# A change to a kernel

A Trainium2 kernel in raw Bass. Each change is traced through the code before it is run; then its result is given, and at the end why.

## The inputs

The reference program's inputs, by name, type and shape:

~~~text
x: float32 [4, 256, 128]
ctx_1024: float32 [4, 64, 128]
g_xattn: float32 [2]
g_ffn: float32 [2]
L0_xattn_Wq: float32 [128, 128]
L0_xattn_bq: float32 [128]
L0_xattn_Wk: float32 [128, 128]
L0_xattn_bk: float32 [128]
L0_xattn_Wv: float32 [128, 128]
L0_xattn_bv: float32 [128]
L0_ffn_router_w: float32 [8, 128]
L0_ffn_w1: float32 [8, 256, 128]
L0_ffn_w2: float32 [8, 128, 256]
L1_xattn_Wq: float32 [128, 128]
L1_xattn_bq: float32 [128]
L1_xattn_Wk: float32 [128, 128]
L1_xattn_bk: float32 [128]
L1_xattn_Wv: float32 [128, 128]
L1_xattn_bv: float32 [128]
L1_xattn_Wp: float32 [128, 128]
L1_xattn_bp: float32 [128]
L1_ffn_w_gate: float32 [384, 128]
L1_ffn_w_up: float32 [384, 128]
L1_ffn_w_down: float32 [128, 384]
~~~

## The kernel

This version passes the check below. Parts that the changes do not touch are left out, as marked.

~~~python
import numpy as np
D = 128
BATCH, SEQ, CTX = 4, 256, 64
TOKENS = BATCH * SEQ
HALVES = 2
HT = TOKENS // HALVES
TILES = HT // D
BPH = BATCH // HALVES
TPB = SEQ // D
EXPERTS = 8
FC = 2
HEADS, HD = 16, 8
INTER = 384
IC = INTER // D
# ... lines 15 to 28 left out
ROW = {"bv0": 0, "bq1": 128, "bk1": 256, "bv1": 384, "bp1": 512, "g": 640}
ROW_COLS = 644
G_XATTN0, G_XATTN1, G_FFN0, G_FFN1 = 0, 1, 2, 3
def build(nc, x, packa, packb, rows, experts, lpbq, gates, out):
# ... lines 33 to 39 left out
    X = mybir.AxisListType.X
    ctx = ExitStack()
    with ctx:
        def sb(name, shape, dt=f32):
            return ctx.enter_context(nc.sbuf_tensor(name, shape, dt))
        def sem(name):
            return ctx.enter_context(nc.semaphore(name))
        bank = [ctx.enter_context(nc.psum_tensor(f"bank{i}", [128, 512], f32)) for i in range(8)]
        stream = sb("stream", [128, 3, TOKENS])
        xin, x2, x3 = (stream[:, k, :].rearrange("p (t d) -> p t d", d=D) for k in range(3))
# ... lines 50 to 59 left out
        def B(name):
            return pb[:, PB[name]:PB[name] + D]
        def R(name, n=D):
            return row[0:1, ROW[name]:ROW[name] + n]
        ident = sb("ident", [128, 128])
        ones = sb("ones", [128, 256])
        one32 = sb("one32", [128, 32])
# ... lines 67 to 72 stand in the diff
        kT = sb("kT", [128, BATCH * CTX])
        wqk = sb("wqk", [128, BATCH * CTX])
        v0 = sb("v0", [128, HALVES, D])
        k1 = sb("k1", [128, HALVES, D])
# ... lines 77 to 81 left out
        NUM, DEN = D, 2 * HEADS
# ... lines 83 to 87 left out
        rstd = sb("rstd", [128, HALVES, TILES])
        shift = sb("shift", [128, HALVES, TILES])
        xn = sb("xn", [128, 8, D])
        xT = sb("xT", [128, TOKENS])
# ... lines 92 to 113 left out
        NB = 4
# ... lines 115 to 121 left out
        h_hi, h_lo = buffers(high_parts, 0, NB), buffers(low_parts, 0, NB)
        w_hi, w_lo = buffers(we_hi, 0, EXPERTS), buffers(we_lo, 0, EXPERTS)
        def raw(e):
            return wexp[:, e * 512:(e + 1) * 512]
        ge, hm = buffers(hidden, 0, NB), buffers(hidden, NB, NB)
        yT = xT
        y0 = sb("y0", [128, TOKENS])
        qe, qn, qmax, inv, qeT, ao, aoT = [], [], [], [], [], [], []
        q_exp, q_soft = sb("q_exp", [128, TOKENS]), sb("q_soft", [128, TOKENS])
        gate_rows = (q_exp, q_soft)
# ... lines 132 to 141 left out
        late_rows = [t[:, :, :].rearrange("p t d -> p (t d)") for t in (xn, x4)]
# ... lines 143 to 147 left out
        wT = sb("wT", [128, 3 * IC, D])
        wT_hi = sb("wT_hi", [128, 3 * IC, D], f32r)
        wT_lo = sb("wT_lo", [128, 3 * IC, D], f32r)
# ... lines 151 to 185 left out
        x_in = [sem(f"x_in{h}") for h in range(HALVES)]
        exp_in = [sem(f"exp_in{k}") for k in range(2)]
        pa_in, pb_in, row_in, lpbq_in, out_done = map(
            sem, ("pa_in", "pb_in", "row_in", "lpbq_in", "out_done"))
        const_ready, const_late, number_ready, pool_step = map(
            sem, ("const_ready", "const_late", "number_ready", "pool_step"))
        dve_step, zero_ready, ident_ready = map(sem, ("dve_step", "zero_ready", "ident_ready"))
        kT_mm, kT_ready, v0_mm, v0_ready, g_mm, tg_ready = map(
            sem, ("kT_mm", "kT_ready", "v0_mm", "v0_ready", "g_mm", "tg_ready"))
        wqk_mm, wqk_ready, kv1_mm, k1_ready, k1_soft = map(
            sem, ("wqk_mm", "wqk_ready", "kv1_mm", "k1_ready", "k1_soft"))
        kv_mm, kv_raw_ready, kv_ready = map(sem, ("kv_mm", "kv_raw_ready", "kv_ready"))
        var_ready, rstd_ready, xn_ready, xT_mm, xT_ready = map(
            sem, ("var_ready", "rstd_ready", "xn_ready", "xT_mm", "xT_ready"))
        s_mm, s_sub, shift_ready, xn_act, pr_ready, prT_mm, prT_ready, pv_mm = map(
            sem, ("s_mm", "s_sub", "shift_ready", "xn_act", "pr_ready", "prT_mm", "prT_ready", "pv_mm"))
        xhi_ready, xlo_ready, rw_ready, lg_mm, lg_read, dm_ready, ex_ready = map(
            sem, ("xhi_ready", "xlo_ready", "rw_ready", "lg_mm", "lg_read", "dm_ready", "ex_ready"))
# ... lines 204 to 213 stand in the diff
        yT_ready, yN_mm, x3_ready = map(sem, ("yT_ready", "yN_mm", "x3_ready"))
        q_mm, q_sub, qe_ready, qeT_mm, qeT_ready, inv_ready, qn_ready = map(
            sem, ("q_mm", "q_sub", "qe_ready", "qeT_mm", "qeT_ready", "inv_ready", "qn_ready"))
        nd_mm, ao_ready, aoT_mm, aoT_ready, proj_mm, x4_ready = map(
            sem, ("nd_mm", "ao_ready", "aoT_mm", "aoT_ready", "proj_mm", "x4_ready"))
        x4T_mm, x4T_ready, wb_scale, wb_ready, wT_mm, wT_ready, wT_split = map(
            sem, ("x4T_mm", "x4T_ready", "wb_scale", "wb_ready", "wT_mm", "wT_ready", "wT_split"))
        amax_ready = {k: sem(f"amax_ready_{k}") for k in STG}
        gmax_ready = {k: sem(f"gmax_ready_{k}") for k in STG}
        mul_ready = {k: sem(f"mul_ready_{k}") for k in STG}
        xmax_mm, xmax_ready = map(sem, ("xmax_mm", "xmax_ready"))
        nx_ready, xq_ready, gu_mm, gu_ready, n3_ready = map(
# ... lines 226 to 250 stand in the diff
            return t[:, h * HT:(h + 1) * HT]
        def tiles(t, h):
            return t[:, h * TILES:(h + 1) * TILES, :]
        def by_head(t):
            return t[:, :].rearrange("p (a c) -> p a c", c=HD)
        block = ctx.enter_context(nc.Block())
        @block.sync
        def _(sp):
            xv = x.rearrange("b (t p) d -> p (b t) d", p=128)
            sp.dma_start(xin[:, 0:TILES, :], xv[:, 0:TILES, :]).then_inc(x_in[0], 16)
            sp.dma_start(pa[:, :], packa).then_inc(pa_in, 16)
            sp.dma_start(xin[:, TILES:, :], xv[:, TILES:, :]).then_inc(x_in[1], 16)
            sp.dma_start(pb[:, :], packb).then_inc(pb_in, 16)
            for k in range(2):
# ... lines 265 to 285 stand in the diff
            sp.wait_ge(out_done, 16 * HALVES)
        @block.gpsimd
        def _(pool):
# ... lines 289 to 293 left out
            def link(ins):
                pool.wait_ge(pool_step, step(ins))
            def rstd_of(n):
                pool.wait_ge(var_ready, n)
                h = (n - 1) % HALVES
                pool.tensor_tensor(rstd[:, h, :], var[:, h, :], neg_half[:, :], ALU.pow).then_inc(rstd_ready, 1)
# ... lines 300 to 326 left out
            for e in range(4, EXPERTS):
                low_weights(e)
            for b in range(BATCH):
# ... lines 330 to 339 stand in the diff
            for k in range(BPH):
                pool.wait_ge(kv_raw_ready, k + 1)
                for h in range(HALVES):
                    b = h * BPH + k
                    pool.tensor_tensor(kv[:, b, 0:D], kv_raw[:, k, h, 0:D],
                                       head_mask[:, :, :].rearrange("p a b -> p (a b)"), ALU.mult)
# ... lines 346 to 356 stand in the diff
                    pool.wait_ge(inv_ready, h * BPH + t // TPB + 1)
                    last = pool.tensor_tensor(by_head(qn[h])[:, t * HEADS:(t + 1) * HEADS, :],
                                              by_head(qe[h])[:, t * HEADS:(t + 1) * HEADS, :],
                                              r[:, t, :].unsqueeze(2).broadcast_to([128, HEADS, HD]), ALU.mult)
# ... lines 361 to 369 left out
        def _(act):
            def evac(dst, src, ready, n, done):
                act.wait_ge(ready, n)
                act.activation(dst, src, ACT.Copy).then_inc(done, 1)
            def normalise(src, n):
# ... lines 375 to 381 stand in the diff
                last.then_inc(xn_act, 1)
            def high_weights(e):
                cols = slice(0, 512 if split(e) else 256)
                act.wait_ge(exp_in[2 * e // EXPERTS], 16)
                act.activation(w_hi[e][:, cols], raw(e)[:, cols], ACT.Copy).then_inc(we_high, 1)
            act.dma_start(row[:, :], rows).then_inc(row_in, 16)
# ... lines 388 to 391 left out
            act.activation(wqk[:, :], bank[5][:, 0:256], ACT.Copy).then_inc(wqk_ready, 1)
# ... lines 393 to 411 left out
            normalise(x2, 3)
            prob_columns(1)
            act.wait_ge(k1_soft, 1)
# ... lines 415 to 433 stand in the diff
            def gate_columns(h):
# ... lines 435 to 441 stand in the diff
                k = slice(IC * c, IC * c + IC)
                act.activation(wT_hi[:, k, :], src, ACT.Copy)
# ... lines 444 to 458 stand in the diff
            gelu(6)
            gelu(7)
            first_expert(1)
            gate_columns(1)
            gelu(8)
# ... lines 464 to 486 stand in the diff
                evac(qeT[h], bank[4 + h][:, :], qeT_mm, h + 1, qeT_ready)
            for h in range(HALVES):
                evac(aoT[h], bank[4 + h][:, :], aoT_mm, h + 1, aoT_ready)
# ... lines 490 to 495 left out
            for h in range(HALVES):
                act.wait_ge(xT_mm, 7 + h)
                act.activation(half(nx, h), bank[6 + h][:, :], ACT.Copy, scale=mul["x"][:, :]).then_inc(xq_ready, 1)
# ... lines 499 to 503 left out
            for c in range(IC):
                act.activation(ng[:, c, :], gq[:, c, :], ACT.Copy, scale=mul["g"][:, :]).then_inc(ng_ready, 1)
# ... lines 506 to 509 left out
                if c > 0:
                    act.wait_ge(sg_ready, c + 1)
                    act.activation(sq[:, c, :], sg[:, c, :], ACT.Copy, scale=SIG_STEPS).then_inc(sq_ready, 1)
# ... lines 513 to 517 left out
            for c in range(1, IC):
                act.activation(n3[:, c, :], pg[:, c, :], ACT.Copy, scale=mul["p"][:, :]).then_inc(n3_ready, 1)
            act.wait_ge(mul_ready["o"], 1)
            for n in range(1, IC * HALVES):
# ... lines 522 to 524 left out
                if h == 1:
                    act.wait_ge(n4_ready, n)
                    act.activation(half(o_hi[:, c, :], h), half(n4[:, c, :], h), ACT.Copy).then_inc(ohi_ready, 1)
        @block.vector
        def _(dve):
# ... lines 530 to 534 left out
            def link(ins):
                dve.wait_ge(dve_step, step(ins))
            dve.memset(zero16[:, :], 0.0).then_inc(zero_ready, 1)
            step(dve.memset(ident[:, :], 0.0))
            link(dve.memset(one32[:, :], 1.0))
            link(dve.tensor_tensor_scan(col32[:, :], one32[:, :], one32[:, :], 0.0, ALU.add, ALU.mult))
            link(dve.transpose(prow32[:, :], col32[:, :]))
# ... lines 542 to 547 stand in the diff
                dve.wait_ge(dve_step, m)
                for t in range(TILES):
                    m = step(dve.bn_aggr(mv[:, h, t, :], stats[:, h, t, :]))
                dve.wait_ge(dve_step, m)
                dve.tensor_scalar(var[:, h, :], mv[:, h, :, 1], LN_EPS, None, ALU.add).then_inc(var_ready, 1)
            def rstd_of(n):
# ... lines 554 to 568 left out
                dve.scalar_tensor_tensor(out=rstd[:, h, :], in0=rs_q[:, :], scalar=5.0 * RS * RS, in1=y1_,
                                         op0=ALU.add, op1=ALU.mult).then_inc(rstd_ready, 1)
            def normalise(src, n):
                h = (n - 1) % HALVES
                dve.wait_ge(rstd_ready, n)
                dve.scalar_tensor_tensor(out=shift[:, h, :], in0=mv[:, h, :, 0], scalar=-1.0,
                                         in1=rstd[:, h, :], op0=ALU.mult, op1=ALU.mult).then_inc(shift_ready, 1)
                if n > 2:
                    dve.wait_ge(xT_mm, n - 2)
                for t in range(DVE_TILES[n]):
                    last = dve.tensor_scalar(xn[:, h * TILES + t, :], src[:, h * TILES + t, :],
                                             mv[:, h, t, 0:1], rstd[:, h, t:t + 1], ALU.subtract, ALU.mult)
                last.then_inc(xn_ready, 1)
# ... lines 582 to 585 left out
            def weight_scales():
                dve.wait_ge(lpbq_in, 16)
                link(dve.tensor_reduce(wb_max[:, :], wq4[:, :, :].rearrange("p c (b k) -> p (c b) k", k=QBLOCK),
                                       X, ALU.max, apply_absolute_value=True))
                link(dve.tensor_scalar(wb_s[:, :], wb_max[:, :], 1.0 / WQMAX, QMIN_SCALE, ALU.mult, ALU.max))
                step(dve.reciprocal(wb_r[:, :], wb_s[:, :]))
            def weight_rounds():
                dve.wait_ge(dve_step, steps[0])
                dve.tensor_tensor(wb_n[:, :, :], blocks(wq4), over_block(wb_r), ALU.mult).then_inc(wb_scale, 1)
# ... lines 595 to 647 left out
            def gates_of(h, n):
# ... lines 649 to 658 left out
                dve.tensor_tensor(gate, top1, top2, ALU.add).then_inc(gate_ready, 1)
# ... lines 660 to 662 left out
            def keys_less_max():
                dve.wait_ge(k1_ready, 1)
                link(dve.tensor_reduce(k1max[:, :], keys_by_head(k1), X, ALU.max))
                dve.tensor_tensor(keys_by_head(k1), keys_by_head(k1),
                                  k1max[:, :].unsqueeze(2).broadcast_to(kwide), ALU.subtract).then_inc(k1_soft, 1)
# ... lines 668 to 670 left out
            def keys_softmax(n):
                dve.wait_ge(dve_step, n)
                link(dve.reciprocal(k1max[:, :], k1sum[:, :]))
                dve.tensor_tensor(keys_by_head(k1), keys_by_head(k1e),
                                  k1max[:, :].unsqueeze(2).broadcast_to(kwide), ALU.mult).then_inc(k1_soft, 1)
# ... lines 676 to 699 left out
            top_values(0)
            normalise(x2, 4)
            gates_of(0, top_places(0))
# ... lines 703 to 726 stand in the diff
                if k == 0:
                    dve.wait_ge(y0_ready, h + 1)
                    dve.tensor_tensor(half(y0, h), half(y0, h), half(late_rows[0], h), ALU.mult).then_inc(late_gated, 1)
                else:
                    dve.wait_ge(y_done, GATED)
                    dve.tensor_tensor(half(y1, h), bank[h][:, :], half(late_rows[1], h), ALU.mult)\
                        .then_inc(late_gated, 1)
            def late_sum(h):
# ... lines 735 to 763 stand in the diff
                                         scalar=tg[:, G_FFN0:G_FFN0 + 1],
                                         in1=tiles(x2, h).rearrange("p t d -> p (t d)"),
# ... lines 766 to 775 stand in the diff
            def sums_inverted(h):
                for k in range(BPH):
                    dve.wait_ge(nd_mm, h * BPH + k + 1)
                    dve.reciprocal(inv[h][:, k * TPB:(k + 1) * TPB, :, :].rearrange("p t k a -> p t (k a)"),
                                   nd(h, k)[:, :, NUM:]).then_inc(inv_ready, 1)
            def attention(h):
                for t in range(TILES):
                    k = t // TPB
                    dve.wait_ge(inv_ready, h * BPH + k + 1)
# ... lines 785 to 789 left out
            def add_q(h, n):
                dve.wait_ge(dve_step, n)
                dve.wait_ge(qn_ready, h + 1)
                dve.tensor_tensor(ao[h], ao[h], qn[h][:, :], ALU.add).then_inc(ao_ready, 1)
            def add_linear_attention(h):
                dve.wait_ge(proj_mm, h + 1)
                dve.scalar_tensor_tensor(out=tiles(x4, h).rearrange("p t d -> p (t d)"), in0=bank[2 + h][:, :],
                                         scalar=tg[:, G_XATTN1:G_XATTN1 + 1],
                                         in1=tiles(x3, h).rearrange("p t d -> p (t d)"),
# ... lines 799 to 810 stand in the diff
            sums_inverted(1)
            add_q(1, attention(1))
            add_linear_attention(0)
            statistics(x4, 0)
            add_linear_attention(1)
            normalise(x4, 7)
            def tokens_max(column, t):
# ... lines 818 to 828 stand in the diff
            def max_over(k, n):
                dve.wait_ge(dve_step, steps[0])
                dve.tensor_reduce(amax1[k][:, :], amax[k][:, 0:n], X, ALU.max).then_inc(amax_ready[k], 1)
# ... lines 832 to 856 left out
            dve.tensor_reduce(xmax[:, :], bank[3][0:1, 0:128], X, ALU.max).then_inc(xmax_ready, 1)
# ... lines 858 to 862 left out
            for h in range(HALVES):
                dve.wait_ge(xq_ready, h + 1)
                dve.tensor_copy(half(xhi, h), half(nx, h)).then_inc(nx_high, 1)
# ... lines 866 to 947 left out
            for h in range(HALVES):
                dve.wait_ge(dn_mm, h + 1)
                dve.scalar_tensor_tensor(out=half(res, h), in0=bank[6 + h][:, :], scalar=tscale[:, :],
                                         in1=half(x4T, h), op0=ALU.mult, op1=ALU.add).then_inc(res_ready, 1)
        @block.tensor
        def _(pe):
            mm = pe.matmul
# ... lines 955 to 961 stand in the diff
                return last
            def normalised(dst, n):
# ... lines 964 to 970 stand in the diff
                    last = transposes(dst, xn, h, range(DVE_TILES[n], TILES))
                last.then_inc(xT_mm, 1)
            def three(dst, whi, wlo, xh, xl, start, stop, low_ready=None):
                mm(dst, whi, xh, start=start, stop=False)
                mm(dst, wlo, xh, start=False, stop=False)
                if low_ready:
                    pe.wait_ge(*low_ready)
                return mm(dst, whi, xl, start=False, stop=stop)
            def bias_rows(dst, k):
                for part in (row_hi, row_lo):
                    mm(dst[:, :], ones_r[:, :], part[:, k, :].unsqueeze(1).broadcast_to([1, TILES, D]),
                       start=(part is row_hi), stop=False)
# ... lines 983 to 992 left out
            def score_products(h):
                s = bank[h][:, 0:TILES * CTX]
                pe.wait_ge(xT_ready, h + 1)
# ... lines 996 to 1001 left out
            def prob_columns(h):
                pe.wait_ge(pr_ready, h + 1)
                for k in range(TPB):
                    at = (1 - h) * 256 + k * D
# ... lines 1006 to 1020 left out
            mm(bank[0][:, 0:256], A("wkT", D), A("ctxT", 256), start=True, stop=True).then_inc(kT_mm, 1)
            keep_warm(7, 5)
            pe.wait_ge(kT_ready, 1)
            mm(bank[5][:, 0:256], A("wq", D), kT[:, :], start=True, stop=True).then_inc(wqk_mm, 1)
            keep_warm(7, 6)
            pe.wait_ge(ident_ready, 4)
# ... lines 1027 to 1029 left out
            mm(bank[2][:, 0:4], ones[0:1, 0:128], R("g", 4), start=True, stop=True).then_inc(g_mm, 1)
# ... lines 1031 to 1044 left out
            context_rows(bank[2][:, 0:256], B("wkT"), R("bk1")).then_inc(kv1_mm, 1)
            context_rows(bank[2][:, 256:512], B("wvT"), R("bv1")).then_inc(kv1_mm, 1)
            keep_warm(6, 6)
            prob_columns(1)
# ... lines 1049 to 1057 stand in the diff
                    if n == 0:
                        pe.wait_ge(xhi_ready, h + 1)
                        pe.wait_ge(we_split, e + 1)
                        if p >= NB:
                            pe.wait_ge(gelu_done, p - NB + 1)
                        mm(out_, w_hi[e][:, k], half(xhi, h), start=True, stop=False)
                    elif n == 1:
                        mm(out_, w_lo[e][:, k], half(xhi, h), start=False, stop=False)
# ... lines 1066 to 1073 stand in the diff
                    k = slice(h * HT + t * D, h * HT + (t + 1) * D)
                    at = t * EXPERTS
                    last = three(bank[2 + h][:, at:at + EXPERTS], xhi[:, k], xlo[:, k], rw_hi[:, :], rw_lo[:, :],
                                 True, True)
                    if t < TILES - 1:
# ... lines 1079 to 1116 stand in the diff
            def experts_to_tokens(h):
                pe.wait_ge(yT_ready, h + 1)
                for t in range(TILES):
                    last = pe.transpose(bank[4 + h][:, t * D:(t + 1) * D], half(yT, h)[:, t * D:(t + 1) * D],
                                        ident[:, :])
                last.then_inc(yN_mm, 1)
            def gate_columns(h):
                pe.wait_ge(lg_read, h + 1)
                pe.wait_ge(gate_ready, h + 1)
                for t in range(TILES):
                    last = pe.transpose(bank[2 + h][0:EXPERTS, t * D:(t + 1) * D], gate_[:, h * TILES + t, :],
                                        ident[:, :])
                last.then_inc(gateT_mm, 1)
            pe.wait_ge(exp_in[0], 16)
            first_pair(0)
# ... lines 1132 to 1148 stand in the diff
            y_first(6)
# ... lines 1150 to 1163 stand in the diff
                    rows_ = slice(k * CTX, (k + 1) * CTX)
                    for h in range(HALVES):
                        last = mm(bank[2 + k][:, h * (D + 1):(h + 1) * (D + 1)], k1[rows_, h, :], v1[rows_, h, :],
                                  start=True, stop=True)
# ... lines 1168 to 1197 stand in the diff
                    at = (t % TPB) * (NUM + DEN)
                    last = mm(nd_bank(h, t // TPB)[:, at:at + NUM + DEN], qeT[h][:, t * D:(t + 1) * D],
                              kv[:, h * BPH + t // TPB, :], start=True, stop=True)
# ... lines 1201 to 1222 left out
            pe.transpose(bank[3][0:1, 0:128], amax1["x"][:, 0:1], ident[:, :]).then_inc(xmax_mm, 1)
# ... lines 1224 to 1228 left out
            pe.wait_ge(wT_split, IC)
# ... lines 1230 to 1251 left out
def kernel(**inputs):
# ... lines 1253 to 1262 left out
    rows = np.concatenate([a["L0_xattn_bv"], a["L1_xattn_bq"], a["L1_xattn_bk"], a["L1_xattn_bv"],
# ... lines 1264 to 1276 left out
    gates = nc.dram_tensor("gates", (EXPERTS, TOKENS), _mybir.dt.float32).ap()
# ... lines 1278 to 1280 left out
~~~

## The check

Each version is built for the chip and then run in the instruction-level simulator with its race detector on. The run must end, and the outputs must be finite and agree with the reference within bounds. A version can fail by a data race, a semaphore race, a deadlock, NaN or inf, wrong values, a read of memory that it has not written, or a refusal by the build. The simulator fills memory that was never written with NaN and refuses most reads of bytes that still belong to an earlier tile.

## Change 1, to the kernel above

~~~diff
--- before.py
+++ after.py
@@ -67,6 +67,9 @@
         col32 = sb("col32", [128, 32])
         prow32 = sb("prow32", [128, 32])
         zero16 = sb("zero16", [128, 512], f16)
+        centre = sb("centre", [128, 128])
+        wqc = sb("wqc", [128, D])
+        bq_rows = sb("bq_rows", [128, D])
         head_mask = sb("head_mask", [128, HEADS, HD])
         number = sb("number", [128, EXPERTS])
         neg_half = sb("neg_half", [128, TILES])
@@ -204,10 +207,9 @@
         gate_ready, gateT_mm = map(sem, ("gate_ready", "gateT_mm"))
         gateT_ready = [sem(f"gateT_ready{h}") for h in range(HALVES)]
         gates_out = [sem(f"gates_out{h}") for h in range(HALVES)]
-        third_in = [sem(f"third_in{h}") for h in range(HALVES)]
         late_in = [sem(f"late_in{e}") for e in range(2)]
         pv_read, y0_ready, late_gated = map(sem, ("pv_read", "y0_ready", "late_gated"))
-        rows_in = [sem(f"rows_in{odd}") for odd in range(2)]
+        rows_in = [sem(f"rows_in{k}") for k in range(4)]
         we_high, we_split, z_ready = map(sem, ("we_high", "we_split", "z_ready"))
         gelu_done, gated, hi_done, lo_done, y_done = map(
             sem, ("gelu_done", "gated", "hi_done", "lo_done", "y_done"))
@@ -226,25 +228,34 @@
             sem, ("nx_ready", "xq_ready", "gu_mm", "gu_ready", "n3_ready"))
         ng_ready, sg_ready, sq_ready, nu_ready, n4_ready, ohi_ready, olo_ready = map(
             sem, ("ng_ready", "sg_ready", "sq_ready", "nu_ready", "n4_ready", "ohi_ready", "olo_ready"))
+        centre_ready, wqc_mm, wqc_ready, q_read = map(sem, ("centre_ready", "wqc_mm", "wqc_ready", "q_read"))
+        bias_in = sem("bias_in")
         dn_mm, res_ready, nx_high, ohi_dve, scale_ready = map(
             sem, ("dn_mm", "res_ready", "nx_high", "ohi_dve", "scale_ready"))
         UNITS = EXPERTS * HALVES * FC
         FIRST = HALVES * FC
         LATE = 2
         GATED = LATE * FIRST
-        NATIVE = (0, 1, EXPERTS - 1)
+        NATIVE = (0, 1, 2, EXPERTS - 1)
         ORDER = [0, 1, 4, 5, 2, 3] + list(range(6, UNITS))
+        UNIT = [(u // FIRST, (u // FC) % HALVES, u % FC) for u in ORDER]
+        RING = 4
         def split(e):
             return e not in NATIVE
-        def place_of(u):
-            return ORDER.index(u)
-        def split_count(u):
-            return sum(split(k // FIRST) for k in range(u + 1))
-        def slot_user(u):
-            return max((k for k in range(u % NB, u, NB) if split(k // FIRST)), default=None)
-        DVE_TILES = {1: 2, 2: 4, 3: 2, 4: 2, 5: 2, 6: 2, 7: 2, 8: 2}
+        def split_count(p):
+            return sum(split(UNIT[k][0]) for k in range(p + 1))
+        def slot_user(p):
+            return max((k for k in range(p % NB, p, NB) if split(UNIT[k][0])), default=None)
+        def pair_of(p):
+            return (p - GATED) // FC
+        PAIRS = [UNIT[p][:2] for p in range(GATED, UNITS, FC)]
+        def rows_at(k):
+            return half(gate_rows[k % RING // HALVES], k % HALVES)
+        DVE_TILES = {1: 2, 2: 4, 3: 2, 4: 2, 7: 2, 8: 2}
         def by_act(n):
-            return sum(DVE_TILES[k] < TILES for k in range(1, n + 1))
+            return sum(DVE_TILES[k] < TILES for k in DVE_TILES if k <= n)
+        def norms_to(n):
+            return sum(k <= n for k in DVE_TILES)
         def nd_bank(h, k):
             return bank[6 + h] if k == 0 else bank[h]
         def half(t, h):
@@ -265,21 +276,24 @@
                 part = slice(k * EXPERTS * 256, (k + 1) * EXPERTS * 256)
                 sp.dma_start(wexp[:, part], experts[:, part]).then_inc(exp_in[k], 16)
             sp.dma_start(wq4[:, :, :], lpbq).then_inc(lpbq_in, 16)
+            at = ROW["bq1"]
+            sp.dma_start(bq_rows[:, :], rows[0:1, at:at + D].broadcast_to([128, D])).then_inc(bias_in, 16)
             for h in range(HALVES):
                 sp.wait_ge(gateT_ready[h], 1)
                 sp.dma_start(half(gates, h), half(gateT, h)).then_inc(gates_out[h], 16)
                 sp.wait_ge(gates_out[h], 16)
-                sp.dma_start(half(gate_rows[0], h), half(gates, h)[2:3, :].broadcast_to([128, HT]))\
-                    .then_inc(third_in[h], 16)
-            for e in range(3, EXPERTS):
-                if e >= 4:
-                    sp.wait_ge(gated, (e - 3) * HALVES * FC)
-                sp.dma_start(gate_rows[e % 2][:, :], gates[e:e + 1, :].broadcast_to([128, TOKENS]))\
-                    .then_inc(rows_in[e % 2], 16)
-                if e == 3:
-                    for k in range(LATE):
-                        sp.dma_start(late_rows[k], gates[k:k + 1, :].broadcast_to([128, TOKENS]))\
-                            .then_inc(late_in[k], 16)
+                e = PAIRS[h][0]
+                sp.dma_start(rows_at(h), half(gates, h)[e:e + 1, :].broadcast_to([128, HT])).then_inc(rows_in[h], 16)
+            for k in range(HALVES, len(PAIRS)):
+                e, h = PAIRS[k]
+                if k >= RING:
+                    sp.wait_ge(gated, (k - RING + 1) * FC)
+                sp.dma_start(rows_at(k), half(gates, h)[e:e + 1, :].broadcast_to([128, HT]))\
+                    .then_inc(rows_in[k % RING], 16)
+                if k == RING - 1:
+                    for late in range(LATE):
+                        sp.dma_start(late_rows[late], gates[late:late + 1, :].broadcast_to([128, TOKENS]))\
+                            .then_inc(late_in[late], 16)
             for h in range(HALVES):
                 sp.wait_ge(res_ready, h + 1)
                 sp.dma_start(half(out, h), half(res, h)).then_inc(out_done, 16)
@@ -330,10 +344,17 @@
                 pool.tensor_tensor(kv[:, b, D + HEADS:], head_mask[:, :, 0], head_mask[:, :, 0], ALU.mult)
             pool.wait_ge(row_in, 16)
             pool.tensor_tensor(ones_r[:, :], ones[0:1, 0:128], ones[0:1, 0:128], ALU.mult)
-            for k, name in enumerate(("bq1", "bp1")):
+            for k, name in ((1, "bp1"),):
                 link(pool.tensor_tensor(row_hi[:, k, :], R(name), ones[0:1, 0:128], ALU.mult))
                 pool.tensor_tensor(row_lo[:, k, :], R(name), row_hi[:, k, :].bitcast(f32), ALU.subtract)
             pool.drain().then_inc(const_late, 1)
+            def low_columns(c):
+                pool.wait_ge(wT_ready, c + 1)
+                k = slice(IC * c, IC * c + IC)
+                pool.tensor_tensor(wT_lo[:, k, :], wT[:, k, :], wT_hi[:, k, :].bitcast(f32), ALU.subtract)\
+                    .then_inc(wT_split, 1)
+            for c in range(IC):
+                low_columns(c)
             rstd_of(5)
             rstd_of(6)
             mask = head_mask[:, :, 0]
@@ -346,11 +367,6 @@
                     pool.tensor_tensor(kv[:, b, D:D + HEADS], kv_raw[:, k, h, D:D + 1].broadcast_to([128, HEADS]), mask,
                                        ALU.mult)
             pool.drain().then_inc(kv_ready, 1)
-            for c in range(IC):
-                pool.wait_ge(wT_ready, c + 1)
-                k = slice(IC * c, IC * c + IC)
-                pool.tensor_tensor(wT_lo[:, k, :], wT[:, k, :], wT_hi[:, k, :].bitcast(f32), ALU.subtract)\
-                    .then_inc(wT_split, 1)
             for h in range(HALVES):
                 r = inv[h][:, :, 1, :]
                 for t in range(TILES):
@@ -375,7 +391,7 @@
                 h = (n - 1) % HALVES
                 if n > 2:
                     act.wait_ge(xT_mm, n - 2)
-                act.wait_ge(shift_ready, n)
+                act.wait_ge(shift_ready, norms_to(n))
                 for t in range(DVE_TILES[n], TILES):
                     last = act.activation(xn[:, h * TILES + t, :], src[:, h * TILES + t, :], ACT.Identity,
                                           bias=shift[:, h, t:t + 1], scale=rstd[:, h, t:t + 1])
@@ -415,19 +431,18 @@
             act.activation(k1e[:, :, :], k1[:, :, :], ACT.Exp).then_inc(k1_soft, 1)
             evac(half(xhi, 0), bank[0][:, :], xT_mm, 3, xhi_ready)
             act.activation(table_load[:, 0:1], row[0:1, 0:1], ACT.Gelu)
-            def gelu(u):
-                p = place_of(u)
+            def gelu(p):
                 act.wait_ge(z_ready, p + 1)
                 if NB <= p < GATED + NB:
                     act.wait_ge(y_done, p - NB + 1)
                 elif p >= GATED + NB:
                     act.wait_ge(gated, p - NB - GATED + 1)
                 act.activation(ge[p % NB][:, :], bank[4 + p % NB][:, :], ACT.Gelu).then_inc(gelu_done, 1)
-            def high(u):
-                act.wait_ge(gated, u - GATED + 1)
-                if slot_user(u) is not None:
-                    act.wait_ge(y_done, slot_user(u) + 1)
-                act.activation(h_hi[u % NB][:, :], hm[u % NB][:, :], ACT.Copy).then_inc(hi_done, 1)
+            def high(p):
+                act.wait_ge(gated, p - GATED + 1)
+                if slot_user(p) is not None:
+                    act.wait_ge(y_done, slot_user(p) + 1)
+                act.activation(h_hi[p % NB][:, :], hm[p % NB][:, :], ACT.Copy).then_inc(hi_done, 1)
             def gate_tanh(h):
                 act.wait_ge(dm_ready, h + 1)
                 act.activation(ex_[:, h, :], g2_[:, h, :], ACT.Tanh, scale=0.5).then_inc(ex_ready, 1)
@@ -435,7 +450,7 @@
                 act.wait_ge(gateT_mm, h + 1)
                 act.activation(half(gateT, h), bank[2 + h][0:EXPERTS, :], ACT.Copy).then_inc(gateT_ready[h], 1)
             def first_expert(h):
-                evac(half(y0, h), bank[h][:, :], y_done, place_of(FC * h + FC - 1) + 1, y0_ready)
+                evac(half(y0, h), bank[h][:, :], y_done, ORDER.index(FC * h + FC - 1) + 1, y0_ready)
             def weight_columns(c):
                 act.wait_ge(wT_mm, c + 1)
                 src = bank[c % 2][:, 0:IC * D].rearrange("p (c d) -> p c d", d=D)
@@ -444,15 +459,15 @@
                 act.activation(wT[:, k, :], src, ACT.Copy).then_inc(wT_ready, 1)
             gelu(0)
             gelu(1)
-            gelu(4)
-            gelu(5)
+            gelu(2)
+            gelu(3)
             gate_tanh(0)
             normalise(x2, 4)
             first_expert(0)
             evac(half(xhi, 1), bank[1][:, :], xT_mm, 4, xhi_ready)
             high_weights(3)
-            gelu(2)
-            gelu(3)
+            gelu(4)
+            gelu(5)
             gate_columns(0)
             high_weights(4)
             gate_tanh(1)
@@ -464,23 +479,24 @@
             gelu(9)
             high_weights(5)
             gelu(10)
+            gelu(11)
             high_weights(6)
-            gelu(11)
             high_weights(7)
-            for u in range(GATED, UNITS):
-                if split(u // FIRST):
-                    high(u)
-                if 2 * FIRST <= u - 2 and u + 2 < UNITS:
-                    gelu(u + 2)
-                if u in (26, 29, 30):
-                    weight_columns({26: 0, 29: 1, 30: 2}[u])
+            for p in range(GATED, UNITS):
+                if split(UNIT[p][0]):
+                    high(p)
+                if GATED + NB <= p + 2 < UNITS:
+                    gelu(p + 2)
+                if p in (26, 28, 30):
+                    weight_columns((p - 26) // 2)
+                if p == 23:
+                    evac(wqc[:, :], bank[1][:, 0:D], wqc_mm, 1, wqc_ready)
             act.activation(table_load[:, 1:2], row[0:1, 0:1], ACT.Exp)
+            for h in range(HALVES):
+                evac(half(xT, h), bank[6 + h][:, :], xT_mm, 5 + h, xT_ready)
             for k in range(BPH):
                 evac(kv_raw[:, k, :, :].rearrange("p h d -> p (h d)"), bank[2 + k][:, 0:HALVES * (D + 1)],
                      kv_mm, k + 1, kv_raw_ready)
-            for h in range(HALVES):
-                normalise(x3, 5 + h)
-                evac(half(xT, h), bank[6 + h][:, :], xT_mm, 5 + h, xT_ready)
             for h in range(HALVES):
                 act.wait_ge(q_sub, h + 1)
                 act.activation(qe[h][:, :], qe[h][:, :], ACT.Exp).then_inc(qe_ready, 1)
@@ -542,6 +558,8 @@
             for q in range(0, 128, 32):
                 dve.tensor_tensor(ident[q:q + 32, q:q + 32], col32[q:q + 32, :], prow32[q:q + 32, :], ALU.is_equal)\
                     .then_inc(ident_ready, 1)
+            dve.wait_ge(ident_ready, 4)
+            dve.tensor_scalar(centre[:, :], ident[:, :], -1.0 / D, None, ALU.add).then_inc(centre_ready, 1)
             def statistics(src, h):
                 for t in range(TILES):
                     m = step(dve.bn_stats(stats[:, h, t, :], src[:, h * TILES + t, :]))
@@ -703,24 +721,26 @@
             low_tokens(1)
             keys_sum()
             keys_softmax(steps[0])
+            weight_scales()
+            weight_rounds()
             top_values(1)
             gates_of(1, top_places(1))
-            def gate_unit(u):
-                e, h = u // FIRST, (u // FC) % HALVES
-                dve.wait_ge(gelu_done, u + 1)
-                if e == 2:
-                    dve.wait_ge(third_in[h], 16)
-                elif u % FIRST == 0:
-                    dve.wait_ge(rows_in[e % 2], 16 * ((e - 1) // 2))
-                if u >= GATED + NB:
-                    dve.wait_ge(hi_done, split_count(u - NB))
-                dve.tensor_tensor(hm[u % NB][:, :], ge[u % NB][:, :], half(gate_rows[e % 2], h), ALU.mult)\
-                    .then_inc(gated, 1)
-            def low(u):
-                dve.wait_ge(hi_done, split_count(u))
-                if slot_user(u) is not None:
-                    dve.wait_ge(y_done, slot_user(u) + 1)
-                dve.tensor_tensor(h_lo[u % NB][:, :], hm[u % NB][:, :], h_hi[u % NB][:, :].bitcast(f32),
+            def gate_unit(p):
+                k = pair_of(p)
+                dve.wait_ge(gelu_done, p + 1)
+                if UNIT[p][2] == 0:
+                    dve.wait_ge(rows_in[k % RING], 16 * (k // RING + 1))
+                if p >= GATED + NB:
+                    if split(UNIT[p - NB][0]):
+                        dve.wait_ge(hi_done, split_count(p - NB))
+                    else:
+                        dve.wait_ge(y_done, p - NB + 1)
+                dve.tensor_tensor(hm[p % NB][:, :], ge[p % NB][:, :], rows_at(k), ALU.mult).then_inc(gated, 1)
+            def low(p):
+                dve.wait_ge(hi_done, split_count(p))
+                if slot_user(p) is not None:
+                    dve.wait_ge(y_done, slot_user(p) + 1)
+                dve.tensor_tensor(h_lo[p % NB][:, :], hm[p % NB][:, :], h_hi[p % NB][:, :].bitcast(f32),
                                   ALU.subtract).then_inc(lo_done, 1)
             def late_gate(k, h):
                 dve.wait_ge(late_in[k], 16)
@@ -735,29 +755,24 @@
                 dve.wait_ge(late_gated, LATE * HALVES)
                 dve.tensor_tensor(half(y0, h), half(y0, h), half(y1, h), ALU.add).then_inc(late_gated, 1)
             gate_unit(GATED)
-            for u in range(GATED, UNITS):
-                if u + 1 < UNITS:
-                    gate_unit(u + 1)
-                if split(u // FIRST):
-                    low(u)
-                if u == 10:
-                    weight_scales()
-                elif u == 13:
-                    weight_rounds()
-                elif u == 16:
+            for p in range(GATED, UNITS):
+                if p + 1 < UNITS:
+                    gate_unit(p + 1)
+                if split(UNIT[p][0]):
+                    low(p)
+                if p == 16:
                     weight_values()
-                elif u in (18, 19):
-                    late_gate(1, u - 18)
-                elif u in (21, 22):
-                    late_gate(0, u - 21)
-                elif u in (25, 27):
-                    late_sum((u - 25) // 2)
+                elif p in (18, 19):
+                    late_gate(1, p - 18)
+                elif p in (21, 22):
+                    late_gate(0, p - 21)
+                elif p in (24, 25):
+                    late_sum(p - 24)
             def experts_sum(h):
                 dve.wait_ge(y_done, UNITS - 2 * (HALVES - 1 - h))
                 dve.wait_ge(late_gated, LATE * HALVES + h + 1)
                 dve.tensor_tensor(half(yT, h), bank[2 + h][:, :], half(y0, h), ALU.add).then_inc(yT_ready, 1)
             experts_sum(0)
-            experts_sum(1)
             def add_experts(h):
                 dve.wait_ge(yN_mm, h + 1)
                 dve.scalar_tensor_tensor(out=tiles(x3, h).rearrange("p t d -> p (t d)"), in0=bank[4 + h][:, :],
@@ -766,10 +781,19 @@
                                          op0=ALU.mult, op1=ALU.add).then_inc(x3_ready, 1)
                 dve.wait_ge(x3_ready, h + 1)
             wide = [128, TILES * HEADS, HD]
+            def q_values(h):
+                dve.wait_ge(bias_in, 16)
+                dve.wait_ge(rstd_ready, 5 + h)
+                dve.wait_ge(q_mm, h + 1)
+                for t in range(TILES):
+                    k = slice(t * D, (t + 1) * D)
+                    n = dve.scalar_tensor_tensor(out=qe[h][:, k], in0=bank[h][:, k], scalar=rstd[:, h, t:t + 1],
+                                                 in1=bq_rows[:, :], op0=ALU.mult, op1=ALU.add)
+                n.then_inc(q_read, 1)
             def q_less_max(h):
-                dve.wait_ge(q_mm, h + 1)
-                link(dve.tensor_reduce(qmax[h][:, :], by_head(bank[h]), X, ALU.max))
-                dve.tensor_tensor(by_head(qe[h]), by_head(bank[h]), qmax[h][:, :].unsqueeze(2).broadcast_to(wide),
+                dve.wait_ge(q_read, h + 1)
+                link(dve.tensor_reduce(qmax[h][:, :], by_head(qe[h]), X, ALU.max))
+                dve.tensor_tensor(by_head(qe[h]), by_head(qe[h]), qmax[h][:, :].unsqueeze(2).broadcast_to(wide),
                                   ALU.subtract).then_inc(q_sub, 1)
             def nd(h, k):
                 return nd_bank(h, k)[:, 0:TPB * (NUM + DEN)].rearrange("p (t c) -> p t c", c=NUM + DEN)
@@ -799,12 +823,12 @@
                                          op0=ALU.mult, op1=ALU.add).then_inc(x4_ready, 1)
                 dve.wait_ge(x4_ready, h + 1)
             add_experts(0)
+            experts_sum(1)
             statistics(x3, 0)
             add_experts(1)
-            normalise(x3, 5)
             statistics(x3, 1)
-            normalise(x3, 6)
-            for h in range(HALVES):
+            for h in range(HALVES):
+                q_values(h)
                 q_less_max(h)
             sums_inverted(0)
             add_q(0, attention(0))
@@ -818,11 +842,11 @@
                 step(dve.tensor_reduce(amax["x"][:, column:column + 1], t.rearrange("p t d -> p (t d)"),
                                        X, ALU.max, apply_absolute_value=True))
             statistics(x4, 1)
-            dve.wait_ge(xn_ready, 7)
+            dve.wait_ge(xn_ready, norms_to(7))
             dve.wait_ge(xn_act, by_act(7))
             tokens_max(0, tiles(xn, 0))
             normalise(x4, 8)
-            dve.wait_ge(xn_ready, 8)
+            dve.wait_ge(xn_ready, norms_to(8))
             tokens_max(1, tiles(xn, 1)[:, 0:TILES // 2, :])
             dve.wait_ge(xn_act, by_act(8))
             tokens_max(2, tiles(xn, 1)[:, TILES // 2:, :])
@@ -955,7 +979,7 @@
             def keep_warm(b, n):
                 for _ in range(n):
                     mm(bank[b][:, 0:256], zero16[:, 0:128], zero16[:, 0:256], start=True, stop=True)
-            WARM_XN = {5: (7, 0), 6: (7, 0), 7: (1, 4), 8: (1, 20)}
+            WARM_XN = {7: (1, 4), 8: (1, 20)}
             def transposes(dst, src, h, which=range(TILES)):
                 for t in which:
                     last = pe.transpose(dst[:, t * 128:(t + 1) * 128], src[:, h * TILES + t, :], ident[:, :])
@@ -964,7 +988,7 @@
                 if n in WARM_XN:
                     keep_warm(*WARM_XN[n])
                 h = (n - 1) % HALVES
-                pe.wait_ge(xn_ready, n)
+                pe.wait_ge(xn_ready, norms_to(n))
                 last = transposes(dst, xn, h, range(DVE_TILES[n]))
                 if DVE_TILES[n] < TILES:
                     pe.wait_ge(xn_act, by_act(n))
@@ -1049,9 +1073,8 @@
             normalised(bank[0], 3)
             attend(1)
             keep_warm(1, 4)
-            def z_passes(u, which):
-                e, h, c = u // FIRST, (u // FC) % HALVES, u % FC
-                p = place_of(u)
+            def z_passes(p, which):
+                e, h, c = UNIT[p]
                 out_ = bank[4 + p % NB][:, :]
                 k = slice(c * D, (c + 1) * D)
                 for n in which:
@@ -1066,8 +1089,8 @@
                     else:
                         pe.wait_ge(xlo_ready, h + 1)
                         mm(out_, w_hi[e][:, k], half(xlo, h), start=False, stop=True).then_inc(z_ready, 1)
-            def z_unit(u):
-                z_passes(u, (0, 1, 2))
+            def z_unit(p):
+                z_passes(p, (0, 1, 2))
             def logits(h, beside):
                 pe.wait_ge(xlo_ready, h + 1)
                 for t in range(TILES):
@@ -1079,38 +1102,39 @@
                         z_passes(beside[t // 2], (0, 1) if t % 2 == 0 else (2,))
                 last.then_inc(lg_mm, 1)
                 z_passes(beside[1], (2,))
-            def first_pair(h):
-                for u in (FC * h, FC * h + 1):
-                    z_passes(u, (0, 1))
-                for u in (FC * h, FC * h + 1):
-                    z_passes(u, (2,))
-            def y_first(u):
-                e, h, c = u // FIRST, (u // FC) % HALVES, u % FC
+            def first_pair(p):
+                for k in (p, p + 1):
+                    z_passes(k, (0, 1))
+                for k in (p, p + 1):
+                    z_passes(k, (2,))
+            def y_first(p):
+                e, h, c = UNIT[p]
                 k = slice(256 + c * D, 256 + (c + 1) * D)
-                p = place_of(u)
                 pe.wait_ge(gelu_done, p + 1)
                 if e > 0 and c == 0:
                     pe.wait_ge(y0_ready, h + 1)
                 mm(bank[h][:, :], raw(e)[:, k], ge[p % NB][:, :], start=c == 0, stop=c == FC - 1).then_inc(y_done, 1)
-            def y_unit(u):
-                e, h, c = u // FIRST, (u // FC) % HALVES, u % FC
+            def y_unit(p):
+                e, h, c = UNIT[p]
                 k = slice(256 + c * D, 256 + (c + 1) * D)
                 start, stop = e == LATE and c == 0, e == EXPERTS - 1 and c == FC - 1
                 if start:
                     pe.wait_ge(gateT_ready[h], 1)
                 if split(e):
-                    pe.wait_ge(hi_done, split_count(u))
-                    last = three(bank[2 + h][:, :], w_hi[e][:, k], w_lo[e][:, k], h_hi[u % NB][:, :],
-                                 h_lo[u % NB][:, :], start, stop, (lo_done, split_count(u)))
+                    pe.wait_ge(hi_done, split_count(p))
+                    last = three(bank[2 + h][:, :], w_hi[e][:, k], w_lo[e][:, k], h_hi[p % NB][:, :],
+                                 h_lo[p % NB][:, :], start, stop, (lo_done, split_count(p)))
                 else:
-                    pe.wait_ge(gated, u - GATED + 1)
-                    last = mm(bank[2 + h][:, :], raw(e)[:, k], hm[u % NB][:, :], start=start, stop=stop)
+                    pe.wait_ge(gated, p - GATED + 1)
+                    last = mm(bank[2 + h][:, :], raw(e)[:, k], hm[p % NB][:, :], start=start, stop=stop)
                 last.then_inc(y_done, 1)
             def weight_columns(c):
                 pe.wait_ge(wb_ready, 1)
                 pe.wait_ge(late_gated, HALVES)
                 if c >= 2:
                     pe.wait_ge(wT_ready, c - 1)
+                if c == 1:
+                    pe.wait_ge(wqc_ready, 1)
                 for k in range(IC):
                     last = pe.transpose(bank[c % 2][:, k * D:(k + 1) * D], wb_i[:, IC * c + k, :], ident[:, :])
                 last.then_inc(wT_mm, 1)
@@ -1132,17 +1156,17 @@
             pe.wait_ge(rw_ready, 1)
             pe.wait_ge(k1_ready, 2)
             pe.wait_ge(pv_read, HALVES)
-            logits(0, (4, 5))
+            logits(0, (2, 3))
             y_first(0)
             y_first(1)
             normalised(bank[1], 4)
+            y_first(2)
+            y_first(3)
+            gate_columns(0)
+            first_pair(4)
+            logits(1, (6, 7))
             y_first(4)
             y_first(5)
-            gate_columns(0)
-            first_pair(1)
-            logits(1, (6, 7))
-            y_first(2)
-            y_first(3)
             z_unit(8)
             gate_columns(1)
             z_unit(9)
@@ -1150,14 +1174,18 @@
             y_first(7)
             z_unit(10)
             z_unit(11)
-            for u in range(GATED, UNITS):
-                if u == UNITS - 1:
+            for p in range(GATED, UNITS):
+                if p == UNITS - 1:
                     experts_to_tokens(0)
-                y_unit(u)
-                if u + NB < UNITS:
-                    z_unit(u + NB)
-                if u in (25, 28, 29):
-                    weight_columns({25: 0, 28: 1, 29: 2}[u])
+                y_unit(p)
+                if p + NB < UNITS:
+                    z_unit(p + NB)
+                if p == 22:
+                    pe.wait_ge(centre_ready, 1)
+                    pe.wait_ge(late_gated, HALVES)
+                    mm(bank[1][:, 0:D], centre[:, :], B("wqT"), start=True, stop=True).then_inc(wqc_mm, 1)
+                if p in (25, 27, 29):
+                    weight_columns((p - 25) // 2)
             def key_products():
                 pe.wait_ge(k1_soft, 3)
                 for k in range(BPH):
@@ -1168,30 +1196,28 @@
                     last.then_inc(kv_mm, 1)
             pe.wait_ge(const_late, 1)
             pe.wait_ge(wT_ready, IC)
-            for h in range(HALVES):
-                bias_rows(bank[h], 0)
             experts_to_tokens(1)
+            pe.wait_ge(x3_ready, 1)
+            transposes(bank[6], x3, 0).then_inc(xT_mm, 1)
             key_products()
-            keep_warm(6, 8)
-            for h in range(HALVES):
-                normalised(bank[6 + h], 5 + h)
+            pe.wait_ge(x3_ready, HALVES)
+            transposes(bank[7], x3, 1).then_inc(xT_mm, 1)
+            for h in range(HALVES):
                 pe.wait_ge(xT_ready, 3 + h)
                 for t in range(TILES):
-                    last = mm(bank[h][:, t * D:(t + 1) * D], half(xT, h)[:, t * D:(t + 1) * D], B("wqT"),
-                              start=False, stop=(t == TILES - 1))
+                    last = mm(bank[h][:, t * D:(t + 1) * D], half(xT, h)[:, t * D:(t + 1) * D], wqc[:, :],
+                              start=True, stop=True)
                 last.then_inc(q_mm, 1)
-            pe.wait_ge(x3_ready, HALVES)
+            pe.wait_ge(kv_raw_ready, BPH)
+            for k in range(HALVES):
+                bias_rows(bank[2 + k], 1)
+            keep_warm(5, 4)
             for h in range(HALVES):
                 pe.wait_ge(qe_ready, h + 1)
                 for t in range(TILES):
                     last = pe.transpose(bank[4 + h][:, t * D:(t + 1) * D], qe[h][:, t * D:(t + 1) * D], ident[:, :])
                 last.then_inc(qeT_mm, 1)
-                if h == 0:
-                    keep_warm(7, 3)
-                else:
-                    pe.wait_ge(kv_raw_ready, BPH)
-                    for k in range(HALVES):
-                        bias_rows(bank[2 + k], 1)
+                keep_warm(5 if h == 0 else 7, 3)
                 pe.wait_ge(kv_ready, 1)
                 pe.wait_ge(qeT_ready, h + 1)
                 for t in range(TILES):
~~~

### Trace

1. The diff, hunk by hunk.
 - Buffers: `centre`, `wqc`, `bq_rows`, each [128,128] f32.
 - Semaphores: `third_in` goes; `rows_in` has four; `centre_ready`, `wqc_mm`, `wqc_ready`, `q_read`, `bias_in` are new.
 - Tables: expert 2 joins `NATIVE`; units are indexed by position `p` through `UNIT`; `RING`, `PAIRS`, `rows_at`, `norms_to`; entries 5 and 6 leave `DVE_TILES`.
 - SP: bias broadcast, half-row ring of four, late rows at k=3.
 - Pool: only `bp1` is split; `low_columns` moves before `rstd_of(5)`.
 - ACT: shift count, gelu order, `weight_columns` at 26/28/30, `wqc` evacuation at 23, x3 normalisation gone, xT before kv.
 - DVE: `centre`, early weight scales, new `gate_unit` wait, late sums at 24/25, `q_values`, moved `experts_sum(1)`.
 - PE: warm-up table, position indexing, `wqc` product in bank 1, x3 transposes into banks 6/7, q products with `start=True`, moved `bias_rows` and warm-ups.

2. Positions. ORDER gives p0,1 = expert 0 half 0; p2,3 = expert 1 half 0; p4,5 = expert 0 half 1; p6,7 = expert 1 half 1; from p8 position equals unit. The renamed calls issue the same units as before. `first_expert(1)` waits y_done `ORDER.index(3)+1` = 6, which `y_first(5)` supplies. `y_first(2)` waits y0_ready 1 before bank 0 restarts. This holds.

3. Row ring. PAIRS holds 12 entries, (2,0) to (7,1). k=0,1 fill the halves of `gate_rows[0]`, k=2,3 those of `gate_rows[1]`. Does k=4 overwrite a live row? It waits gated 2, and units 8 and 9 are pair 0. k=7 waits gated 8; k=11 waits gated 16, whose last unit is 23, pair 7. The unit waits are 16, 32, 48 for k//4 = 0, 1, 2. Can one `rows_in` count mix two DMAs? The next DMA on it is issued after `gated` from a unit that already waited for the previous 16, so no two are in flight. DRAM `gates` is read after both `gates_out` waits for k≥2, and after its own half for k=0,1.

4. Expert 2 native. `y_unit(8)` uses `raw(2)` and `hm[0]` with start, after `gateT_ready[0]` and gated 1. Its full 512-column start precedes later f32r products with start False in the same bank, so accumulation is sound. Is `hm[0]` rewritten by unit 12 too soon? `gate_unit(12)` waits y_done 9, and 8 first products plus `y_unit(8)` make 9. For unit 16, unit 12 is split, so hi_done 1 is waited. `low(12)` is covered by gelu_done 17, since z(16) follows `y_unit(12)`, which waited lo_done 1, and the three products read `h_hi`/`h_lo`, not `hm`. `gate_unit(31)` waits hi_done split_count(27) = 16, the full count. The body of `low_weights` is left out; the printed `high_weights` follows `split`.

5. Could the y_done wait close a cycle? DVE at p=11 wants `y_unit(8)`, which wants `gateT_ready[0]` and gated 1, both issued before the loops. gelu(12) at ACT p=10 wants gated 1 and z 13; PE issues z 12 right after `y_unit(8)`. High(16) wants y_done 13; `y_unit(12)` wants lo_done 1, from `low(12)` after `gate_unit(13)`, whose gelu(13) is issued at ACT p=11. It advances.

6. `h_hi` slots: slot_user(12) finds only native predecessors and gives None; slot_user(16) = 12, wait y_done 13; slot_user(27) = 23, wait 24. These match the readers.

7. Centred weights. DVE waits ident_ready 4 and writes ident − 1/128, a symmetric matrix. PE at p=22 waits centre_ready, then late_gated 2. Who still reads bank 1? `late_gate(1,0)` and `(1,1)` at p=18,19 are the first two `late_gated` increments, both after y_done 8, so bank 1 is free. ACT copies it at p=23; PE column group 1, which writes bank 1, waits wqc_ready. That wait also covers the later reads of `wqc`. At p=22 PE first issues z(26), needing gelu 22, issued by ACT at p=20; no cycle.

8. Weight columns. PE groups after p=25, 27, 29; ACT at 26, 28, 30. At 28 ACT first runs gelu(30), with z(30) issued at PE p=26; gelu(31) at 29 uses z(31), issued at p=27 before group 1. Group 2 reuses bank 0 after wT_ready 1. At p=31 PE wants yT_ready 1: DVE wants y_done 30 (units 0 to 29) and late_gated 5, given by `late_sum(0)` at p=24. Pool `low_columns` wants only wT_ready, which does not depend on `rstd_of(5)`.

9. Early `weight_scales` waits for `lpbq_in`, a DMA issued before SP waits on any gate, so it ends. The declaration of `wb_n` is left out; whether it shares bytes cannot be seen.

10. x3 tail. DVE: add_experts(0) on yN_mm 1, experts_sum(1) on y_done 32 and late_gated 6 (`late_sum(1)`, p=25). PE: experts_to_tokens(1) on yT_ready 2, x3_ready 1, transpose into bank 6. Is bank 6 still being read by gelu(30)? `y_unit(31)` waited gated 24, which followed gelu 32; banks 6 and 7 are clear. ACT overwrites xT half 0, an alias of yT, after xT_mm 5, later on PE than the transpose that read it. Half 1 waits xT_mm 6, after x3_ready 2. No race.

11. q. PE waits xT_ready 3 and 4 and writes banks 0 and 1, free since wT_ready 3. Four `start=True` products go to disjoint columns; the Trainium skill's PSUM page says `first_mm` clears bits, not data, so finished columns survive. The value is rstd·(x3·C·Wq)+bq, equal to the normalised product plus bias. `bq_rows` is guarded by bias_in 16, and `rows[0:1, at:at+D]` uses the same offset as R. `q_values` has one PSUM input, one SBUF tensor and a pointer scalar, legal for VectorE. `rstd` is waited by rstd_ready 5+h. `qe` may reuse the gate rows; their DMAs are behind rows_in waits, and their DVE reads behind y_done 32 in `experts_sum(1)`, since `y_unit(31)` waited gated 24. q_read orders the reduce behind the writes.

12. Reuse afterwards. kv goes to banks 2/3 after yT_ready 2; `bias_rows` follows kv_raw_ready 2 and reads index 1, still written before const_late. ACT does xT before kv, and PE supplies both before waiting, so no cycle. Warm-ups in bank 5 follow x3_ready 2, before qeT half 1 is written; those in bank 7 follow xT_ready 4 and precede its nd products. nd in bank 0 or 1 follows qe_ready, hence q_read.

13. Counts. norms_to(7)=5, norms_to(8)=6; shift_ready and xn_ready gain one per normalise over 1,2,3,4,7,8. by_act(7)=4, by_act(8)=5. xT_mm gets 5 and 6 from the x3 transposes, so 7 and 8 stay valid. `normalise(x4,7)` waits xT_mm 5. The old rstd half is consumed by `q_values` before statistics of x4 raises var_ready 7.

14. Growth is 1.5 KiB per partition, and the total cannot be formed. No fault follows from the printed lines. The riskiest new access is the product into bank 1 at p=22, closed by `pe.wait_ge(late_gated, HALVES)` and by the wqc_ready wait in column group 1. What stays open is the unseen layout of `wb_n` and the body of `low_weights`. The forecast is a pass.

Verdict before the run: it passes the check (chance of passing: 86 in 100).

### Result

The version passed the check.

## Why change 1 passed

A near version failed with a data race:

~~~text
PsumBankConflict: PSUM bank conflict (core 0): PE WRITE(bank6) and the earlier DVE READ(bank6) both use PSUM bank 6, partitions 0-31, and nothing orders them: the earlier instruction is DVE instruction #223 and engine PE is only synchronized with DVE instructions through #222.
Prior Instruction I-928 : DVE Reciprocal wait:S[nd_mm]>=1 out=[dt.float32@inv0_set:[[128, 128], [1, 64]]] in=[dt.float32@bank6_set+128:[[512, 128], [160, 2], [1, 32]]]  update:S[inv_ready]++1
[cut]
~~~

From that version to this one:

~~~diff
--- before.py
+++ after.py
@@ -1218,5 +1218,5 @@
                     last = pe.transpose(bank[4 + h][:, t * D:(t + 1) * D], qe[h][:, t * D:(t + 1) * D], ident[:, :])
                 last.then_inc(qeT_mm, 1)
-                keep_warm(5 if h == 0 else 6, 3)
+                keep_warm(5 if h == 0 else 7, 3)
                 pe.wait_ge(kv_ready, 1)
                 pe.wait_ge(qeT_ready, h + 1)
~~~

The place closest to breaking is the second half of the query tail. After the first half's products, PE runs `keep_warm(5 if h == 0 else 7, 3)`, which overwrites columns 0 to 255 of a bank with zero products, and no wait stands directly before it. At `h == 1`, bank 6 holds the first half's `nd` result (`nd_bank(0, 0)`, 320 columns), and DVE reads it only now, in `sums_inverted(0)`. PE's latest wait that covers DVE work is `qe_ready` 2, which follows `q_sub` 2. That covers `q_less_max(1)` and nothing after it.

The near version warmed bank 6 there. Its message names the reader, a `Reciprocal` waiting `nd_mm` for 1 on `bank6`, DVE #223, with PE ordered only through #222. #222 is likely the last subtract of `q_less_max(1)`. The PE write is not named and is likely this warm-up.

With 7, the bank's last reader is ACT's copy into the second half of `xT`. PE has already waited `xT_ready` 4 for it, and `nd(1, 0)` is written only afterwards. In the first half, bank 5's reader `add_experts(1)` is closed by `x3_ready` 2. The deciding rule, that two engines on one PSUM bank and quadrant need an order, comes from the message and from the Trainium skill's PSUM page.

On a chip. No chip run of this version is shown, and a pass in the simulator leaves that open.

The trace in hindsight. The forecast was right. Step 12 decided it: it closes the bank 5 warm-up by `x3_ready` 2 and the bank 7 one by `xT_ready` 4, ahead of its `nd` products. It did not say that bank 6 still awaited DVE's reads, and step 14 ranked the bank 1 product at p=22 as riskiest; the near run shows the tail warm-up was a tight place too. Steps 4 and 9 left the body of `low_weights` and the layout of `wb_n` open, as those lines are left out. The pass settles in the simulator that neither fails the check, and that the three new buffers fit.

To carry over. When a change adds or moves a warm-up matmul, treat it as a real overwrite of its bank: find that bank's last reader on another engine, and the PE wait already issued that covers this very instruction, not just an earlier one of the same engine.
